# A change to a kernel

A Trainium2 kernel in raw Bass. Each change is traced through the code before it is run; then its result is given, and at the end why.

## The inputs

The reference program's inputs, by name, type and shape:

~~~text
x: float32 [50000, 64]
src: int32 [50000]
dst: int32 [50000]
edge_weight: float32 [50000]
edge_weight_n2: float32 [50000]
L0_gnn_W: float32 [64, 64]
L0_gnn_b: float32 [64]
L0_gnn_deg_coeff: float32 [2]
L0_gnn_coeff_param: float32 [3]
L0_gnn_scale_param: float32 [1]
L1_gnn_mW1: float32 [128, 128]
L1_gnn_mb1: float32 [128]
L1_gnn_mW2: float32 [128, 64]
L1_gnn_mb2: float32 [64]
L1_gnn_uW1: float32 [128, 128]
L1_gnn_ub1: float32 [128]
L1_gnn_uW2: float32 [128, 64]
L1_gnn_ub2: float32 [64]
~~~

## The kernel

This version passes the check below. Parts that the changes do not touch are left out, as marked.

~~~python
import concourse.bass as bass
from concourse import mybir
from contextlib import ExitStack
FP32 = mybir.dt.float32
INT32 = mybir.dt.int32
BF16 = mybir.dt.bfloat16
FP16 = mybir.dt.float16
ALU = mybir.AluOpType
ACT = mybir.ActivationFunctionType
AX = mybir.AxisListType
P = 128
N = 50000
E = 50000
D = 64
DH = 128
R = 8
BLOCK = P * R
BLOCKS = -(-N // BLOCK)
LAST_BASE = N - BLOCK
SLOTS = 8
ROUNDS = BLOCKS // SLOTS
G = 4
ESLOTS = 4
TILES = 392
GROUPS = TILES // G
# ... lines 26 to 36 left out
CHUNKS = -(-TILES // P)
# ... lines 38 to 43 left out
assert BLOCKS % SLOTS == 1 and SLOTS % 2 == 0 and GROUPS % 2 == 0 and TILES * P >= E and REST_E > 0
# ... lines 45 to 72 left out
def count(s, k, back=0, slots=0):
    return (slots or SLOTS) * k + s + 1 - back
def has(s, k, back, slots=0):
    return not isinstance(k, int) or count(s, k, back, slots) > 0
def rows_of(tab, base, r=R):
    return tab[bass.ds(base, P * r), :].rearrange("(p r) d -> p (r d)", r=r)
def build(nc, x, src, dst, edge_weight, edge_weight_n2, W, b, deg_coeff, coeff_param, scale_param,
          mW1, mb1, mW2, mb2, uW1, ub1, uW2, ub2, out):
    ctx = ExitStack()
    with ctx:
# ... lines 83 to 87 left out
        tabs["ends"] = table("ends", [2, TILES, P])
        tabs["rel"] = nc.dram_tensor("rel", [TILES, P], FP16, kind="Internal").ap()
        c = dict(
# ... lines 91 to 95 left out
            ident=sb("ident", [P, P]),
# ... lines 97 to 99 left out
            first_f=sb("first_f", [P, GROUPS, G]),
            in_window=sb("in_window", [P, WK]),
            in_span=sb("in_span", [P, SPAN], FP16),
            rel_col=sb("rel_col", [P, GROUPS, G]),
# ... lines 104 to 111 left out
            mw2=sb("mw2", [P, D]), mb2_row=sb("mb2_row", [P, D]),
# ... lines 113 to 115 left out
            edge_f=sb("edge_f", [P, 3, GROUPS, G]),
            edge_i=sb("edge_i", [P, 2, GROUPS, G], INT32),
            bank=[ctx.enter_context(nc.psum_tensor(f"bank{i}", [P, 512], FP32)) for i in range(8)],
# ... lines 119 to 129 left out
def prepare(nc, c, tabs, src, dst, edge_weight, edge_weight_n2, W, b, deg_coeff, coeff_param,
            scale_param, mW1, mb1, mW2, mb2, uW1, ub1, uW2, ub2):
    with ExitStack() as ctx:
# ... lines 133 to 143 left out
        at = sb("at", [P, 3, CHUNKS])
# ... lines 145 to 150 left out
        TC = GROUPS * G
# ... lines 152 to 169 left out
        with nc.Block() as block:
            @block.sync
            def _(sp):
# ... lines 173 to 184 left out
                for i in range(2):
                    sp.dma_start(tabs["ends"][i, 0:FULL * P, :].rearrange("(c q) e -> q c e", q=P),
                                 rows_f[:, i, 0:FULL, :]).then_inc(ends_stored, 16)
                    sp.dma_start(tabs["ends"][i, FULL * P:TILES, :],
# ... lines 189 to 196 left out
            def _(act):
# ... lines 198 to 205 left out
                mlps = [(c["mw1_odd"][0:D, :], mW1[D:2 * D, :]), (c["mw1_odd"][D:2 * D, :], mW1[0:D, :]), (c["mw1"][:], mW1), (c["mw2"][:], mW2), (c["uw1"][:], uW1), (c["uw2"][:], uW2),
# ... lines 207 to 209 left out
                for to, of in consts:
                    act.dma_start(to, of).then_inc(consts_loaded, 16)
                act.wait_ge(rows_loaded, 12 * 16)
                with nc.allow_non_contiguous_dma(reason="bias columns"):
                    for to, of in mlps:
                        act.dma_start(to, of).then_inc(mlps_loaded, 16)
# ... lines 216 to 220 left out
                nc.scalar.activation(soft[2][:], soft[1][:], ACT.Ln, bias=1.0).then_inc(soft_log, 1)
                act.wait_ge(mlps_loaded, 10 * 16)
            @block.gpsimd
            def _(pool):
# ... lines 225 to 231 left out
                steps.mark(nc.gpsimd.memset(c["ident"][:], 0.0))
# ... lines 233 to 239 left out
                nc.gpsimd.affine_select(out=c["ident"][:], in_=c["ident"][:], compare_op=ALU.not_equal,
# ... lines 241 to 251 left out
            def _(pe):
                pe.wait_ge(pool_made, 8)
                pe.wait_ge(rows_ready, 1)
                for i in range(4):
                    for ch in range(CHUNKS):
                        q = P if ch < FULL else LAST_T
                        last = nc.tensor.transpose(c["bank"][i][:, ch * P:ch * P + q],
                                                   rows_f[0:q, i, ch, :], c["ident"][0:q, 0:q])
                    last.then_inc(cols_done, 1)
                pe.wait_ge(first_ready, 1)
                pe.wait_ge(stats_clear, 3)
                for ch in range(CHUNKS):
                    q = P if ch < FULL else LAST_T
                    nc.tensor.transpose(c["bank"][4][0:1, ch * P:ch * P + q], first[0:q, ch:ch + 1],
                                        c["ident"][0:q, 0:q])
                    nc.tensor.transpose(c["bank"][7][0:1, ch * P:ch * P + q], at[0:q, 1, ch:ch + 1],
                                        c["ident"][0:q, 0:q])
                nc.tensor.matmul(c["bank"][5][0:1, 0:CHUNKS], ones_col[:], short[:], start=True,
                                 stop=True).then_inc(first_done, 1)
                pe.wait_ge(first_row_ready, 1)
                nc.tensor.matmul(c["bank"][6][:, 0:TC], c["ones_row"][:], first_row[:], start=True,
                                 stop=True).then_inc(first_spread, 1)
                pe.wait_ge(rel_ready, 1)
                for ch in range(CHUNKS):
                    q = P if ch < FULL else LAST_T
                    last = nc.tensor.transpose(c["bank"][5][:, ch * P:ch * P + q], rel_f[0:q, ch, :],
                                               c["ident"][0:q, 0:q])
                last.then_inc(rel_turned, 1)
            @block.vector
            def _(dve):
# ... lines 282 to 300 left out
                steps.link(nc.vector.tensor_scalar(at[:, 0, :], first_int[:, 1, :], float(LAST_AT), None, ALU.min))
                steps.mark(nc.vector.tensor_scalar(at[:, 1, :], at[:, 0, :], float(D), None, ALU.mult))
                steps.link(nc.vector.tensor_scalar(at[:, 2, :], at[:, 0, :], float(P), None, ALU.mult))
                nc.vector.tensor_scalar(short[:], greatest[:], WINDOW - 0.5, None, ALU.is_gt).then_inc(first_ready, 1)
                dve.wait_ge(first_done, 1)
                nc.vector.tensor_copy(first_row[:], c["bank"][4][0:1, 0:TC]).then_inc(first_row_ready, 1)
                steps.mark(nc.vector.tensor_copy(c["first_i"][:], c["bank"][4][0:1, 0:TC]))
                steps.mark(nc.vector.tensor_copy(c["at_i"][:], c["bank"][7][0:1, 0:TC]))
                steps.link(nc.vector.tensor_reduce(shorts[:], c["bank"][5][0:1, 0:CHUNKS], AX.X, ALU.add))
                steps.mark(nc.vector.tensor_scalar(c["near"][:], shorts[:], 0.5, None, ALU.is_lt))
                for q, ch in [(P, i) for i in range(FULL)] + [(LAST_T, FULL)]:
                    steps.mark(nc.vector.tensor_scalar(rel_rows[0:q, ch, :], rows_f[0:q, 1, ch, :], first[0:q, ch:ch + 1], CLIP,
                                                       ALU.subtract, ALU.min))
                    steps.mark(nc.vector.tensor_scalar(rel_f[0:q, ch, :], rows_f[0:q, 1, ch, :], at[0:q, 2, ch:ch + 1], CLIP,
# ... lines 315 to 322 left out
                for i in range(2):
                    steps.mark(nc.vector.tensor_copy(flat(ef[:, i, 0:GROUPS, :]), c["bank"][i][:, 0:TC]))
                    steps.mark(nc.vector.tensor_copy(flat(c["edge_i"][:, i, 0:GROUPS, :]), c["bank"][i][:, 0:TC]))
                steps.mark(nc.vector.tensor_copy(adj[:], c["bank"][2][:, 0:TC]))
                dve.wait_ge(consts_loaded, 6 * 16)
                steps.mark(nc.vector.tensor_scalar(soft[0][:, 0:TC], c["bank"][3][:, 0:TC], dc[:, 0:1], dc[:, 1:2],
                                                   ALU.mult, ALU.add))
# ... lines 330 to 333 left out
                steps.link(nc.vector.tensor_tensor(differ[:], flat(ef[:, 0, 0:GROUPS, :]),
                                                   flat(ef[:, 1, 0:GROUPS, :]), ALU.not_equal))
                steps.link(nc.vector.tensor_tensor(adj[:], adj[:], differ[:], ALU.mult))
                dve.wait_ge(mix_exp, 1)
                steps.link(nc.vector.tensor_reduce(cps[3][:, 1:2], cps[1][:], AX.X, ALU.add))
# ... lines 339 to 343 left out
                steps.link(nc.vector.scalar_tensor_tensor(soft[1][:], soft[0][:], 0.0, soft[2][:],
                                                          ALU.max, ALU.add))
                steps.mark(nc.vector.tensor_tensor(flat(ef[:, 2, 0:GROUPS, :]), adj[:], soft[1][:, 0:TC], ALU.mult))
                steps.link(nc.vector.tensor_scalar(c["mix"][:], cps[2][:], soft[1][:, TC:TC + 1], None, ALU.mult))
def rounds_of_blocks(eng, parts, slots=0, blocks=0):
    slots, blocks = slots or SLOTS, blocks or BLOCKS
    full = blocks // slots
    lag = -min(offset for offset, _ in parts)
    first = 1 + max(1, -(-lag // slots))
    def steps(k):
        for j in range(slots):
            for offset, part in parts:
                s, r = (j + offset) % slots, k + (j + offset) // slots
                if not isinstance(k, int) or 0 <= r * slots + s < blocks:
                    part(s, r)
    for k in range(first):
        steps(k)
    with eng.Fori(first, full) as k:
        steps(k)
    for k in range(full, full + first + 1):
        steps(k)
# ... lines 365 to 372 left out
class Slots:
    def __init__(self, nc, c, ctx, tag):
        self.nc, self.ctx, self.tag, self.all = nc, ctx, tag, c["sems"]
    def bufs(self, name, shape, n=SLOTS, dt=FP32):
        return [self.ctx.enter_context(self.nc.sbuf_tensor(f"{self.tag}_{name}{s}", shape, dt)) for s in range(n)]
# ... lines 378 to 381 left out
class LayerNorm:
    def __init__(self, nc, c, slots, h):
        self.nc, self.c, self.h = nc, c, h
        self.x, self.xc, self.sq = (slots.bufs(n, [P, R * D]) for n in ("x", "xc", "sq"))
        self.total, self.mean, self.ssq, self.std, self.rstd = (
            slots.bufs(n, [P, R]) for n in ("total", "mean", "ssq", "std", "rstd"))
# ... lines 388 to 392 left out
    def dve_total(self, dve, s, k):
        dve.wait_ge(self.x_in[s], 16 * (k + 1))
        self.nc.vector.tensor_reduce(self.total[s][:], rows(self.x[s][:]), AX.X,
                                     ALU.add).then_inc(self.total_ready, 1)
# ... lines 397 to 411 left out
    def dve_squares(self, dve, s, k):
        dve.wait_ge(self.sq_ready, count(s, k))
        self.nc.vector.tensor_reduce(self.ssq[s][:], rows(self.sq[s][:]), AX.X,
                                     ALU.add).then_inc(self.ssq_ready, 1)
    def act_std(self, act, s, k):
        act.wait_ge(self.ssq_ready, count(s, k))
        self.nc.scalar.activation(self.std[s][:], self.ssq[s][:], ACT.Sqrt, bias=self.c["eps_ln"][:, 0:1],
# ... lines 419 to 426 left out
def node_phase0(nc, c, tabs, x):
    with ExitStack() as ctx:
        slots = Slots(nc, c, ctx, "n0")
        h, hT, wh, part, x1 = (slots.bufs(n, [P, R * D]) for n in ("h", "hT", "wh", "part", "x1"))
# ... lines 431 to 438 left out
        def _(sp):
# ... lines 440 to 453 left out
            rounds_of_blocks(sp, [(-SLOTS, store), (0, load)])
# ... lines 455 to 458 left out
        def _(dve):
# ... lines 460 to 469 left out
            rounds_of_blocks(dve, [(-2, squares), (0, mean), (-2, normed)])
        @block.gpsimd
        def _(pool):
            def begin_x1(s, k):
# ... lines 474 to 477 left out
                nc.gpsimd.tensor_tensor(x1[s][:], part[s][:], ln.x[s][:], ALU.add).then_inc(x1_ready, 1)
            rounds_of_blocks(pool, [(-1, lambda s, k: ln.pool_centre(pool, s, k)), (-6, begin_x1)])
        @block.scalar
        def _(act):
            def copy_hT(s, k):
# ... lines 483 to 485 left out
                nc.scalar.copy(hT[s][:], turn_bank[s % 2][:]).then_inc(hT_ready, 1)
            def copy_wh(s, k):
# ... lines 488 to 490 left out
                nc.scalar.copy(wh[s][:], wh_bank[s % 2][:]).then_inc(wh_ready, 1)
# ... lines 492 to 494 left out
            rounds_of_blocks(act, [(-3, copy_hT), (-2, lambda s, k: ln.act_std(act, s, k)),
                                   (-1, lambda s, k: ln.act_square(act, s, k)), (-5, copy_wh)])
        @block.tensor
        def _(pe):
            def turn(s, k):
                pe.wait_ge(ln.h_ready, count(s, k))
                if has(s, k, 2):
                    pe.wait_ge(hT_ready, count(s, k, 2))
                for q in range(R // 2):
                    last = nc.tensor.transpose(turn_bank[s % 2][:, q * P:(q + 1) * P],
                                               h[s][:, q * 2 * D:(q + 1) * 2 * D], c["ident"][:])
                last.then_inc(turned, 1)
            def multiply(s, k):
                pe.wait_ge(hT_ready, count(s, k))
                if has(s, k, 2):
# ... lines 510 to 512 left out
                for q in range(R // 2):
                    last = nc.tensor.matmul(wh_bank[s % 2][:, q * P:(q + 1) * P], hT[s][:, q * P:(q + 1) * P],
                                            c["w_blk"][:], start=False, stop=q == R // 2 - 1)
                last.then_inc(wh_done, 1)
            rounds_of_blocks(pe, [(-3, turn), (-4, multiply)])
def node_phase1(nc, c, tabs):
    with ExitStack() as ctx:
        slots = Slots(nc, c, ctx, "n1")
        h = slots.bufs("h", [P, R * D])
# ... lines 522 to 526 left out
        def _(sp):
# ... lines 528 to 530 left out
                if base is LAST_BASE:
                    sp.wait_ge(stored[SLOTS - 1], 16 * k)
                sp.dma_start(rows_of(tabs["h1"], base), h[s][:]).then_inc(stored[s], 16)
            def load(s, k):
                if began(k):
                    sp.wait_ge(ln.xc_ready, count(s, k, SLOTS))
                sp.dma_start(ln.x[s][:], rows_of(tabs["x1"], base_of(s, k))).then_inc(ln.x_in[s], 16)
            rounds_of_blocks(sp, [(1 - SLOTS, store), (0, load)])
            for s in range(SLOTS):
                sp.wait_ge(stored[s], 16 * (ROUNDS + (s == 0)))
        @block.vector
        def _(dve):
            def normed(s, k):
                if began(k):
                    dve.wait_ge(stored[s], 16 * k)
                ln.dve_h(dve, s, k)
            rounds_of_blocks(dve, [(0, lambda s, k: ln.dve_total(dve, s, k)), (-3, lambda s, k: ln.dve_rstd(dve, s, k)),
                                   (0, lambda s, k: ln.dve_mean(dve, s, k)),
                                   (-2, lambda s, k: ln.dve_squares(dve, s, k)), (-3, normed)])
        @block.gpsimd
        def _(pool):
            nc.gpsimd.memset(c["agg"][:], 0.0).then_inc(agg_clear, 1)
            rounds_of_blocks(pool, [(0, lambda s, k: ln.pool_centre(pool, s, k))])
            pool.wait_ge(agg_clear, 1)
        @block.scalar
        def _(act):
            rounds_of_blocks(act, [(-2, lambda s, k: ln.act_std(act, s, k)), (0, lambda s, k: ln.act_square(act, s, k))])
def edge_phase(nc, c, tabs, layer):
    with ExitStack() as ctx:
        slots = Slots(nc, c, ctx, f"e{layer}")
        if layer == 0:
            near = far = EdgeBuffers(c, slots, layer)
        else:
            with ExitStack() as own:
                near = NearBuffers(c, Slots(nc, c, own, f"e{layer}"))
            far = EdgeBuffers(c, slots, layer)
        with nc.Block() as block:
            edge_programs(nc, block, c, tabs, near, far, layer)
def edge_programs(nc, block, c, tabs, near, far, layer):
    def both_ways(eng, close, apart):
        is_near = eng.value_load(c["near"][0:1, 0:1], min_val=0, max_val=1)
        with eng.If(is_near > 0):
            close()
        with eng.Else():
            apart()
    @block.sync
    def _(sp):
        def apart():
            edge_loads(nc, sp, c, tabs, far, layer, False)
            if layer == 1:
                for s in range(ESLOTS):
                    sp.wait_ge(far.added[s], 16 * G * -(-(GROUPS - s) // ESLOTS))
                sp.dma_start(c["agg"][:].rearrange("p (b d) -> p b d", d=D),
                             tabs["agg"][0:NB * P, :].rearrange("(b p) d -> p b d", p=P)).then_inc(far.numbers_in[0], 16)
                sp.wait_ge(far.numbers_in[0], 16 * (1 + -(-GROUPS // ESLOTS)))
        both_ways(sp, lambda: edge_loads(nc, sp, c, tabs, near, layer, True) if layer == 0 else near_sync(nc, sp, c, tabs, near),
                  apart)
    @block.gpsimd
    def _(pool):
        both_ways(pool, lambda: edge_pool(nc, pool, c, tabs, near, layer, True) if layer == 0 else near_pool(nc, pool, c, tabs, near),
                  lambda: edge_pool(nc, pool, c, tabs, far, layer, False))
    @block.vector
    def _(dve):
        both_ways(dve, lambda: edge_vector(nc, dve, c, near, layer, True) if layer == 0 else near_vector(nc, dve, c, near),
                  lambda: edge_vector(nc, dve, c, far, layer, False))
    @block.scalar
    def _(act):
        both_ways(act, lambda: edge_scalar(nc, act, c, near, layer, True) if layer == 0 else near_scalar(nc, act, c, near),
                  lambda: edge_scalar(nc, act, c, far, layer, False))
    @block.tensor
    def _(pe):
        both_ways(pe, lambda: edge_tensor(nc, pe, c, near, layer, True) if layer == 0 else near_tensor(nc, pe, c, near),
                  lambda: edge_tensor(nc, pe, c, far, layer, False))
class NearBuffers:
    def __init__(self, c, slots):
        def bufs(name, shape, n=ESLOTS, dt=FP32):
            return slots.bufs(f"near_{name}", shape, n, dt)
        self.rel = bufs("rel", [P, G * P], dt=FP16)
        self.window = bufs("window", [P, G, WK, D])
        self.ids = bufs("ids", [P, G], dt=INT32)
# ... lines 611 to 617 stand in the diff
        self.rel_in, self.window_in, self.source_in = (
            slots.sems(f"near_{n}", ESLOTS) for n in ("rel_in", "window_in", "source_in"))
        (self.ids_ready, self.to_edge_ready, self.to_node_ready, self.found, self.turned, self.endsT_ready, self.hid_done,
         self.hid_ready, self.mlp_done, self.msgs_ready, self.summed, self.agg_ready, self.waited, self.high_ready, self.left_ready, self.mid_ready, self.low_ready,
         self.sumsT_ready, self.flipped) = (
            slots.sem(f"near_{n}") for n in ("ids_ready", "to_edge_ready", "to_node_ready", "found", "turned", "endsT_ready",
                                             "hid_done", "hid_ready", "mlp_done", "msgs_ready", "summed", "agg_ready", "waited", "high_ready",
                                             "left_ready", "mid_ready", "low_ready", "sumsT_ready", "flipped"))
def near_sync(nc, sp, c, tabs, t):
    def load(s, k):
        if has(s, k, ESLOTS, ESLOTS):
            sp.wait_ge(t.to_edge_ready, WK * count(s, k, ESLOTS, ESLOTS))
        sp.dma_start(t.rel[s][:], tabs["rel"][bass.ds((ESLOTS * k + s) * G, G), :].rearrange("t e -> (t e)")
                     .partition_broadcast(P)).then_inc(t.rel_in[s], 16)
        _, firsts = nc.values_load_multi_w_load_instructions(
            c["first_i"][0:1, bass.ds((ESLOTS * k + s) * G, G)], engines=(mybir.EngineType.SP,), min_val=0,
            max_val=ROWS - WINDOW, skip_runtime_bounds_check_because=CLAMPED)
        if has(s, k, ESLOTS, ESLOTS):
            sp.wait_ge(t.found, count(s, k, ESLOTS, ESLOTS))
        for j in range(G):
            sp.dma_start(t.window[s][:, j].rearrange("p w d -> p (w d)"),
                         rows_of(tabs["h1"], firsts[j], WK)).then_inc(t.window_in[s], 16)
    rounds_of_blocks(sp, [(0, load)], ESLOTS, GROUPS)
def near_pool(nc, pool, c, tabs, t):
    def gather(s, k):
        pool.wait_ge(t.ids_ready, count(s, k, 0, ESLOTS))
        if has(s, k, ESLOTS, ESLOTS):
            pool.wait_ge(t.turned, count(s, k, ESLOTS, ESLOTS))
        pool.sem_inc(t.waited, 1)
        for j in range(G):
            pool.indirect_dma_start(
                out=t.source[s][:, j, :], out_offset=None, in_=tabs["h1"],
                in_offset=bass.IndirectOffsetOnAxis(ap=t.ids[s][:, j:j + 1], axis=0)).then_inc(t.source_in[s], 16)
    rounds_of_blocks(pool, [(0, gather)], ESLOTS, GROUPS)
def near_vector(nc, dve, c, t):
    bank = c["bank"]
    def ids(s, k):
        if has(s, k, ESLOTS, ESLOTS):
            dve.wait_ge(t.source_in[s], 16 * G * k)
        nc.vector.tensor_copy(t.ids[s][:], c["edge_i"][:, 0, bass.ds(ESLOTS * k + s, 1), :].rearrange("p a j -> p (a j)")
                              ).then_inc(t.ids_ready, 1)
    def to_edge(s, k, w):
        if w == 0:
            dve.wait_ge(t.rel_in[s], 16 * (k + 1))
            if has(s, k, 2, ESLOTS):
                dve.wait_ge(t.found, count(s, k, 2, ESLOTS))
        nc.vector.tensor_scalar(t.to_edge[s % 2][:, w, :], t.rel[s][:], c["in_window"][:, w:w + 1], None,
                                ALU.is_equal).then_inc(t.to_edge_ready, 1)
    def to_node(s, k, pair):
        if pair == 0 and has(s, k, 2, ESLOTS):
            dve.wait_ge(t.summed, 2 * count(s, k, 2, ESLOTS))
        for j in (pair, pair + 1):
            nc.vector.tensor_scalar(t.to_node[s % 2][:, j, :], c["in_span"][:],
                                    c["rel_col"][:, bass.ds(ESLOTS * k + s, 1), j:j + 1].rearrange("p a j -> p (a j)"), None,
# ... lines 672 to 678 stand in the diff
        nc.vector.tensor_tensor(t.left[s % 2][:], t.msgs[s % 2][:], t.parts[s % 2][:, 0], ALU.subtract).then_inc(t.left_ready, 1)
    def low(s, k):
        dve.wait_ge(t.mid_ready, count(s, k, 0, ESLOTS))
        nc.vector.tensor_tensor(t.parts[s % 2][:, 2], t.left[s % 2][:], t.parts[s % 2][:, 1], ALU.subtract).then_inc(t.low_ready, 1)
    places = {}
    def place(s, k):
        places[s] = nc.values_load_multi_w_load_instructions(
            c["at_i"][0:1, bass.ds((ESLOTS * k + s) * G, G)], engines=(mybir.EngineType.DVE,), min_val=0,
            max_val=LAST_AT * D, skip_runtime_bounds_check_because=CLAMPED)[1]
    def add(s, k, j):
        if j % 2 == 0:
            dve.wait_ge(t.flipped, 2 * count(s, k, 1, ESLOTS) + j // 2 + 1)
        if j > 0 or has(s, k, 1, ESLOTS):
            dve.wait_ge(t.agg_ready, G * count(s, k, 1, ESLOTS) + j)
        here = c["agg"][:, bass.ds(places[s][j], AB * D)].rearrange("p (b d) -> p b d", d=D)
        sums = bank[6 + j // 2][:].rearrange("p (b h d) -> p b h d", h=2, d=D)[:, :, j % 2, :]
# ... lines 695 to 711 stand in the diff
            act.wait_ge(t.mlp_done, count(s, k, 2, ESLOTS))
        nc.scalar.activation(t.hid[s % 2][:], bank[2][:], ACT.Relu, bias=c["mb1_col"][:, 0:1]).then_inc(t.hid_ready, 1)
    def high(s, k):
        act.wait_ge(t.msgs_ready, count(s, k, 0, ESLOTS))
        if has(s, k, 2, ESLOTS):
            act.wait_ge(t.summed, 2 * count(s, k, 2, ESLOTS))
        nc.scalar.copy(t.parts[s % 2][:, 0], t.msgs[s % 2][:]).then_inc(t.high_ready, 1)
    def mid(s, k):
        act.wait_ge(t.left_ready, count(s, k, 0, ESLOTS))
        nc.scalar.copy(t.parts[s % 2][:, 1], t.left[s % 2][:]).then_inc(t.mid_ready, 1)
    def copy_sums(s, k):
        for pair in range(G // 2):
            act.wait_ge(t.summed, 2 * count(s, k, 1, ESLOTS) + pair + 1)
# ... lines 725 to 731 stand in the diff
        pe.wait_ge(t.to_edge_ready, WK * count(s, k, 0, ESLOTS))
        pe.wait_ge(t.window_in[s], 16 * G * (k + 1))
        if has(s, k, 2, ESLOTS):
            pe.wait_ge(t.endsT_ready, count(s, k, 2, ESLOTS))
        for pair in range(0, G, 2):
            for w in range(WK):
                for j in (pair, pair + 1):
                    half = j % 2 * D
                    last = nc.tensor.matmul(bank[s % 2][half:half + D, j * P:(j + 1) * P], t.window[s][:, j, w, :],
                                            t.to_edge[s % 2][:, w, j * P:(j + 1) * P], start=w == 0, stop=w == WK - 1)
        last.then_inc(t.found, 1)
    def turn(s, k):
        pe.wait_ge(t.source_in[s], 16 * G * (k + 1))
# ... lines 745 to 770 stand in the diff
        pe.wait_ge(t.to_node_ready, G * count(s, k, 0, ESLOTS))
        pe.wait_ge(t.high_ready, count(s, k, 0, ESLOTS))
        pe.wait_ge(t.mid_ready, count(s, k, 0, ESLOTS))
        pe.wait_ge(t.low_ready, count(s, k, 0, ESLOTS))
        if has(s, k, 1, ESLOTS):
            pe.wait_ge(t.sumsT_ready, 2 * count(s, k, 1, ESLOTS))
        for pair in range(G // 2):
            for part in range(3):
                for half in range(2):
                    last = nc.tensor.matmul(bank[4 + pair][half * D:(half + 1) * D, :], t.parts[s % 2][:, part, 2 * pair + half, :],
                                            t.to_node[s % 2][:, 2 * pair + half, :], start=part == 0, stop=part == 2)
            last.then_inc(t.summed, 1)
    def flip(s, k):
        for pair in range(G // 2):
            pe.wait_ge(t.sumsT_ready, 2 * count(s, k, 1, ESLOTS) + pair + 1)
            if has(s, k, 1, ESLOTS):
                pe.wait_ge(t.agg_ready, G * count(s, k, 1, ESLOTS))
            for b in range(AB):
# ... lines 789 to 795 stand in the diff
            return slots.bufs(name, shape, ESLOTS, dt)
        self.src_at = layer
        self.dst_at = 1 - layer
        self.owners = bufs("owners", [P, G * P])
        if layer == 0:
            self.targets = bufs("targets", [P, G * P])
            self.window = bufs("window", [P, G, WK, D])
            self.window_row = bufs("window_row", [P, G, WK])
            self.onehot = bufs("onehot", [P, G, WK, P])
        self.ids = bufs("ids", [P, 2, G], INT32)
        self.ef = bufs("ef", [P, 3, G])
        self.ends = bufs("ends", [P, G, 2, D])
        self.same = bufs("same", [P, G * (G + 1) // 2, P], BF16)
        self.later = bufs("later", [P, G])
        self.trashed = bufs("trashed", [P, 2, G])
        self.to = bufs("to", [P, G], INT32)
        self.msgs, self.sums = bufs("msgs", [P, G, D]), bufs("sums", [P, G, D])
        self.parts, self.left = bufs("parts", [P, 3, G, D], BF16), bufs("left", [P, G, D])
        if layer == 0:
            self.prod, self.sq = bufs("prod", [P, G, D]), bufs("sq", [P, G, 2, D])
            self.dot, self.norm2, self.norm = bufs("dot", [P, G]), bufs("norm2", [P, G, 2]), bufs("norm", [P, G, 2])
            self.small = bufs("small", [P, 7, G])
        else:
            self.endsT, self.hid = bufs("endsT", [P, G * P]), bufs("hid", [P, G * P])
        self.numbers_in, self.window_in = (slots.sems(n, ESLOTS) for n in ("numbers_in", "window_in"))
        self.gathered, self.added = c["gathered"][layer], c["added"][layer]
        (self.onehot_ready, self.found, self.found_ready, self.same_ready, self.ids_ready, self.to_ready,
         self.msgs_ready, self.summed, self.sums_ready, self.steps, self.waited, self.row_ready,
         self.ef_ready, self.apart_ready, self.away_ready, self.zeroed,
         self.high_ready, self.left_ready, self.mid_ready, self.low_ready) = (
            slots.sem(n) for n in ("onehot_ready", "found", "found_ready", "same_ready", "ids_ready", "to_ready",
                                   "msgs_ready", "summed", "sums_ready", "steps", "waited", "row_ready",
                                   "ef_ready", "apart_ready", "away_ready", "zeroed",
                                   "high_ready", "left_ready", "mid_ready", "low_ready"))
        if layer == 0:
            self.norm2_ready, self.norm_ready = (
                slots.sem(n) for n in ("norm2_ready", "norm_ready"))
        else:
            self.turned, self.endsT_ready, self.hid_done, self.hid_ready, self.mlp_done = (
                slots.sem(n) for n in ("turned", "endsT_ready", "hid_done", "hid_ready", "mlp_done"))
        self.ends_used = self.msgs_ready if layer == 0 else self.turned
    def numbers(self, eng, s, k, near):
        eng.wait_ge(self.numbers_in[s], 16 * (2 if near else 1) * (k + 1))
    def all_gathered(self, eng, s, k, near):
        eng.wait_ge(self.gathered[s], 16 * G * (1 if near else 2) * (k + 1))
def same_block(j, i):
    return j * G - j * (j - 1) // 2 + (i - j)
def edge_loads(nc, sp, c, tabs, t, layer, near):
    table = tabs["wh" if layer == 0 else "h1"]
    def numbers(s, k, end):
        return tabs["ends"][end, bass.ds((ESLOTS * k + s) * G, G), :].rearrange("t e -> (t e)").partition_broadcast(P)
    def load(s, k):
        if has(s, k, ESLOTS, ESLOTS):
            sp.wait_ge(t.same_ready, G * count(s, k, ESLOTS, ESLOTS))
            if near:
                sp.wait_ge(t.onehot_ready, count(s, k, ESLOTS, ESLOTS))
        sp.dma_start(t.owners[s][:], numbers(s, k, layer)).then_inc(t.numbers_in[s], 16)
        if not near:
            return
        if layer == 0:
            sp.dma_start(t.targets[s][:], numbers(s, k, 1)).then_inc(t.numbers_in[s], 16)
        if has(s, k, ESLOTS, ESLOTS):
            sp.wait_ge(t.found, count(s, k, ESLOTS, ESLOTS))
        for j in range(G):
            first = sp.value_load(c["first_i"][0:1, bass.ds((ESLOTS * k + s) * G + j, 1)], min_val=0,
                                  max_val=ROWS - WINDOW)
            sp.dma_start(t.window[s][:, j].rearrange("p w d -> p (w d)"),
                         rows_of(table, first, WK)).then_inc(t.window_in[s], 16)
    def clear(s, k):
        sp.dma_start(rows_of(tabs["agg"], (ESLOTS * k + s) * G * P, G), c["zeros"][:, 0:G * D]).then_inc(t.zeroed, 16)
    if layer == 0:
        sp.dma_start(rows_of(tabs["agg"], ROWS - SPARE * P, SPARE), c["zeros"][:]).then_inc(t.zeroed, 16)
        sp.wait_ge(t.zeroed, 16)
    clears = layer == 0 and not near
    rounds_of_blocks(sp, [(0, load)] + [(0, clear)] * clears, ESLOTS, GROUPS)
    if clears:
        sp.wait_ge(t.zeroed, 16 * (1 + GROUPS))
def edge_pool(nc, pool, c, tabs, t, layer, near):
    gathered_tab, added_tab = (tabs["wh"], tabs["x1"]) if layer == 0 else (tabs["h1"], tabs["agg"])
    def gather(s, k):
        pool.wait_ge(t.ids_ready, count(s, k, 0, ESLOTS))
        if has(s, k, ESLOTS, ESLOTS):
            pool.wait_ge(t.ends_used, count(s, k, ESLOTS, ESLOTS))
        pool.sem_inc(t.waited, 1)
        for j in range(G):
            for end, at in ((0, t.src_at), (1, t.dst_at))[:1 if near else 2]:
                pool.indirect_dma_start(
                    out=t.ends[s][:, j, at, :], out_offset=None, in_=gathered_tab,
                    in_offset=bass.IndirectOffsetOnAxis(ap=t.ids[s][:, end, j:j + 1], axis=0),
                ).then_inc(t.gathered[s], 16)
    def scatter(s, k):
# ... lines 887 to 893 left out
        for j in range(G):
            pool.indirect_dma_start(
                out=added_tab, out_offset=bass.IndirectOffsetOnAxis(ap=t.to[s][:, j:j + 1], axis=0),
                in_=t.sums[s][:, j, :], in_offset=None, compute_op=ALU.add).then_inc(t.added[s], 16)
    rounds_of_blocks(pool, [(0, gather), (-3, scatter)], ESLOTS, GROUPS)
    for s in range(ESLOTS):
        pool.wait_ge(t.added[s], 16 * G * -(-(GROUPS - s) // ESLOTS))
def edge_vector(nc, dve, c, t, layer, near):
# ... lines 902 to 904 left out
    def ahead(s, k):
        if has(s, k, ESLOTS, ESLOTS):
            t.all_gathered(dve, s, k - 1, near)
        nc.vector.tensor_copy(t.ids[s][:], of_group(c["edge_i"], s, k)).then_inc(t.ids_ready, 1)
# ... lines 909 to 911 left out
        nc.vector.tensor_tensor(
            t.window_row[s][:], group.unsqueeze(2).to_broadcast([P, G, WK]),
            c["in_window"][:, :].unsqueeze(1).to_broadcast([P, G, WK]), ALU.add).then_inc(t.row_ready, 1)
        dve.wait_ge(t.row_ready, count(s, k, 0, ESLOTS))
        t.numbers(dve, s, k, near)
        if has(s, k, ESLOTS, ESLOTS):
# ... lines 918 to 921 left out
    def match(s, k):
        if has(s, k, ESLOTS, ESLOTS):
# ... lines 924 to 928 left out
        if has(s, k, ESLOTS, ESLOTS):
# ... lines 930 to 939 left out
    def compare(s, k):
# ... lines 941 to 944 left out
        for j in range(G):
            steps.mark(nc.vector.scalar_tensor_tensor(
                t.prod[s][:, j], t.ends[s][:, j, 0, :], 1.0, t.ends[s][:, j, 1, :], ALU.mult, ALU.mult,
                accum_out=t.dot[s][:, j:j + 1]))
        assert steps.made == dot_steps
    def weigh(s, k):
# ... lines 951 to 959 left out
        steps.link(nc.vector.tensor_tensor(a[:, 6, :], a[:, 4, :], a[:, 5, :], ALU.add))
        steps.link(nc.vector.tensor_tensor(a[:, 0, :], a[:, 6, :], t.ef[s][:, 2, :], ALU.mult))
        nc.vector.tensor_tensor(t.msgs[s][:], t.ends[s][:, :, 1, :], a[:, 0, :].unsqueeze(2).to_broadcast([P, G, D]),
                                ALU.mult).then_inc(t.msgs_ready, 1)
        assert steps.made == weigh_steps
    def bias(s, k):
        dve.wait_ge(t.mlp_done, count(s, k, 0, ESLOTS))
        nc.vector.tensor_tensor(t.msgs[s][:], c["bank"][4 + s % 2][:, 0:G * D].rearrange("p (j d) -> p j d", d=D),
                                c["mb2_row"][:, :].unsqueeze(1).to_broadcast([P, G, D]),
                                ALU.add).then_inc(t.msgs_ready, 1)
    def leave(s, k):
        dve.wait_ge(t.high_ready, count(s, k, 0, ESLOTS))
        nc.vector.tensor_tensor(t.left[s][:], t.msgs[s][:], t.parts[s][:, 0], ALU.subtract).then_inc(t.left_ready, 1)
    def low(s, k):
        dve.wait_ge(t.mid_ready, count(s, k, 0, ESLOTS))
        nc.vector.tensor_tensor(t.parts[s][:, 2], t.left[s][:], t.parts[s][:, 1], ALU.subtract).then_inc(t.low_ready, 1)
    def address(s, k):
# ... lines 977 to 982 left out
        if has(s, k, ESLOTS, ESLOTS):
            dve.wait_ge(t.added[s], 16 * G * k)
        nc.vector.tensor_tensor(t.to[s][:], t.trashed[s][:, 1, :], owner, ALU.add).then_inc(t.to_ready, 1)
    if layer == 0:
        parts = [(-3, leave), (0, ahead), (-3, low), (-1, match), (-2, compare), (-2, address), (-2, weigh)]
    else:
        parts = [(-3, low), (0, ahead), (-1, match), (-2, address), (-2, bias), (-2, leave)]
    rounds_of_blocks(dve, parts, ESLOTS, GROUPS)
def edge_scalar(nc, act, c, t, layer, near):
    bank = c["bank"]
    def found(s, k):
        act.wait_ge(t.found, count(s, k, 0, ESLOTS))
        if has(s, k, ESLOTS, ESLOTS):
            act.wait_ge(t.ends_used, count(s, k, ESLOTS, ESLOTS))
        nc.scalar.copy(t.ends[s][:, :, t.dst_at, :],
                       bank[s % 2][:, 0:G * D].rearrange("p (j d) -> p j d", d=D)).then_inc(t.found_ready, 1)
    def norms(s, k):
# ... lines 1000 to 1002 left out
        if has(s, k, ESLOTS, ESLOTS):
            act.wait_ge(t.msgs_ready, count(s, k, ESLOTS, ESLOTS))
        for j in range(G):
            for end in range(2):
                nc.scalar.activation(t.sq[s][:, j, end, :], t.ends[s][:, j, end, :], ACT.Square,
# ... lines 1008 to 1010 left out
    def copy_ends(s, k):
        act.wait_ge(t.turned, count(s, k, 0, ESLOTS))
        nc.scalar.copy(t.endsT[s][:], bank[s % 2][:]).then_inc(t.endsT_ready, 1)
    def relu(s, k):
        act.wait_ge(t.hid_done, count(s, k, 0, ESLOTS))
        nc.scalar.activation(t.hid[s][:], bank[2 + s % 2][:], ACT.Relu,
                             bias=c["mb1_col"][:, 0:1]).then_inc(t.hid_ready, 1)
    def high(s, k):
        act.wait_ge(t.msgs_ready, count(s, k, 0, ESLOTS))
        if has(s, k, ESLOTS, ESLOTS):
            act.wait_ge(t.summed, count(s, k, ESLOTS, ESLOTS))
        nc.scalar.copy(t.parts[s][:, 0], t.msgs[s][:]).then_inc(t.high_ready, 1)
    def mid(s, k):
        act.wait_ge(t.left_ready, count(s, k, 0, ESLOTS))
        nc.scalar.copy(t.parts[s][:, 1], t.left[s][:]).then_inc(t.mid_ready, 1)
    def sums(s, k):
        act.wait_ge(t.summed, count(s, k, 0, ESLOTS))
        if has(s, k, ESLOTS, ESLOTS):
            act.wait_ge(t.added[s], 16 * G * k)
        nc.scalar.copy(t.sums[s][:].rearrange("p j d -> p (j d)"), bank[6 + s % 2][:, 0:G * D]).then_inc(t.sums_ready, 1)
    if layer == 0:
        parts = [(-3, mid), (-2, norms), (-3, sums)] + [(-1, found)] * near + [(-2, high)]
    else:
        parts = [(-3, sums), (-1, copy_ends), (-2, high), (-1, relu), (-2, mid)]
    rounds_of_blocks(act, parts, ESLOTS, GROUPS)
def edge_tensor(nc, pe, c, t, layer, near):
    bank = c["bank"]
    def bank_free(s, k):
        if has(s, k, 2, ESLOTS):
            pe.wait_ge(t.found_ready if layer == 0 else t.endsT_ready, count(s, k, 2, ESLOTS))
    def find(s, k):
# ... lines 1042 to 1044 left out
        for j in range(G):
            for w in range(WK):
                window, onehot = t.window[s][:, j, w, :], t.onehot[s][:, j, w, :]
                if layer == 0:
                    last = nc.tensor.matmul(bank[s % 2][:, j * D:(j + 1) * D], onehot, window,
                                            start=w == 0, stop=w == WK - 1)
                else:
                    last = nc.tensor.matmul(bank[s % 2][0:D, j * P:(j + 1) * P], window, onehot,
                                            start=w == 0, stop=w == WK - 1)
        last.then_inc(t.found, 1)
    def turn(s, k):
# ... lines 1056 to 1058 left out
        for j in range(G):
            if near:
                last = nc.tensor.matmul(bank[s % 2][D:2 * D, j * P:(j + 1) * P], t.ends[s][:, j, t.src_at, :],
                                        c["ident"][:], start=True, stop=True)
            else:
                last = nc.tensor.transpose(bank[s % 2][:, j * P:(j + 1) * P],
                                           t.ends[s][:, j].rearrange("p w d -> p (w d)"), c["ident"][:])
        last.then_inc(t.turned, 1)
    def hidden(s, k):
        pe.wait_ge(t.endsT_ready, count(s, k, 0, ESLOTS))
        if has(s, k, 2, ESLOTS):
            pe.wait_ge(t.hid_ready, count(s, k, 2, ESLOTS))
        nc.tensor.matmul(bank[2 + s % 2][:], c["mw1"][:], t.endsT[s][:], start=True,
                         stop=True).then_inc(t.hid_done, 1)
    def message(s, k):
        pe.wait_ge(t.hid_ready, count(s, k, 0, ESLOTS))
        if has(s, k, 2, ESLOTS):
            pe.wait_ge(t.msgs_ready, count(s, k, 2, ESLOTS))
        for j in range(G):
            last = nc.tensor.matmul(bank[4 + s % 2][:, j * D:(j + 1) * D], t.hid[s][:, j * P:(j + 1) * P],
                                    c["mw2"][:], start=True, stop=True)
        last.then_inc(t.mlp_done, 1)
    def sums(s, k):
# ... lines 1082 to 1085 left out
        if has(s, k, 2, ESLOTS):
            pe.wait_ge(t.sums_ready, count(s, k, 2, ESLOTS))
        for i in range(G):
            for j in range(i + 1):
                for part in range(3):
                    last = nc.tensor.matmul(bank[6 + s % 2][:, i * D:(i + 1) * D], t.same[s][:, same_block(j, i), :],
                                            t.parts[s][:, part, j, :], start=j == 0 and part == 0,
                                            stop=j == i and part == 2)
        last.then_inc(t.summed, 1)
    if layer == 0:
        parts = [(-3, sums)] + [(0, find)] * near
    else:
        parts = [(-3, sums)] + [(-1, find)] * near + [(-1, turn), (-2, message), (-1, hidden)]
    rounds_of_blocks(pe, parts, ESLOTS, GROUPS)
def node_phase2(nc, c, tabs, out):
    with ExitStack() as ctx:
        slots = Slots(nc, c, ctx, "n2")
        H = BLOCK // 2
        tail = N - (BLOCKS - 1) * BLOCK
        assert tail % R == 0
        x1, res = slots.bufs("x1", [P, R, D], 4), slots.bufs("res", [P, R, D], 4)
        hs = slots.bufs("hs", [P, R, 2, D])
        hsT, hid = slots.bufs("hsT", [P, BLOCK], 2), slots.bufs("hid", [P, R, P], 2)
        h1_in, x1_in, stored = slots.sems("h1_in"), slots.sems("x1_in", 4), slots.sems("stored", 4)
        beside_ready, x1_biased, turned, low_ready, high_ready, hid_done, hid_ready, mlp_done, res_ready = (
            slots.sem(n) for n in ("beside_ready", "x1_biased", "turned", "low_ready", "high_ready", "hid_done", "hid_ready",
                                   "mlp_done", "res_ready"))
        bank = c["bank"]
# ... lines 1114 to 1118 left out
        def _(sp):
# ... lines 1120 to 1133 left out
            def load_x1(s, k):
                i, r = fours(s, k)
                if has(s, k, 4):
# ... lines 1137 to 1139 left out
            rounds_of_blocks(sp, [(-6, store), (0, load), (-3, load_x1)])
# ... lines 1141 to 1143 left out
        def _(pool):
            def bias(s, k):
                i, r = fours(s, k)
                pool.wait_ge(x1_in[i], 16 * (r + 1))
                nc.gpsimd.tensor_tensor(x1[i][:], x1[i][:], c["ub2_row"][:, :].unsqueeze(1).to_broadcast([P, R, D]),
                                        ALU.add).then_inc(x1_biased, 1)
            rounds_of_blocks(pool, [(0, bias)])
        def earlier(eng, sem, s, k, per=1):
            if has(s, k, 2):
                eng.wait_ge(sem, per * count(s, k, 2))
        @block.scalar
        def _(act):
            def low(s, k):
                act.wait_ge(turned, count(s, k))
                earlier(act, hid_done, s, k)
                nc.scalar.copy(hsT[s % 2][:, 0:H], bank[0][:]).then_inc(low_ready, 1)
            def relu(s, k):
                act.wait_ge(hid_done, count(s, k))
                earlier(act, mlp_done, s, k)
                for i in range(2):
                    nc.scalar.activation(hid[s % 2][:, :, i * P // 2:(i + 1) * P // 2].rearrange("h r p -> h p r"),
                                         hid_bank[s % 2][i][:].rearrange("h (p r) -> h p r", r=R), ACT.Relu,
                                         bias=c["ub1_col"][:, 0:1]).then_inc(hid_ready, 1)
            rounds_of_blocks(act, [(-1, low), (-2, relu)])
        @block.vector
        def _(dve):
# ... lines 1170 to 1174 left out
            def high(s, k):
                dve.wait_ge(turned, count(s, k))
                earlier(dve, hid_done, s, k)
                nc.vector.tensor_copy(hsT[s % 2][:, H:2 * H], bank[1][:]).then_inc(high_ready, 1)
            def result(s, k):
# ... lines 1180 to 1182 left out
                if has(s, k, 4):
                    dve.wait_ge(stored[i], 16 * r)
                nc.vector.tensor_tensor(res[i][:], bank[6 + s % 2][:].rearrange("p (r d) -> p r d", d=D), x1[i][:],
                                        ALU.add).then_inc(res_ready, 1)
            rounds_of_blocks(dve, [(-1, high), (0, beside), (-3, result)])
        @block.tensor
        def _(pe):
            def turn(s, k):
                pe.wait_ge(beside_ready, count(s, k))
                pe.wait_ge(h1_in[s], 16 * (k + 1))
                if has(s, k, 1):
                    pe.wait_ge(low_ready, count(s, k, 1))
                    pe.wait_ge(high_ready, count(s, k, 1))
                for r in range(R):
                    last = nc.tensor.transpose(bank[r // 4][:, (r % 4) * P:(r % 4 + 1) * P],
                                               hs[s][:, r].rearrange("p w d -> p (w d)"), c["ident"][:])
                last.then_inc(turned, 1)
            def first(s, k):
# ... lines 1201 to 1203 left out
                for i in range(2):
                    last = nc.tensor.matmul(hid_bank[s % 2][i][:], c["uw1"][:], hsT[s % 2][:, i * H:(i + 1) * H],
                                            start=True, stop=True)
                last.then_inc(hid_done, 1)
            def second(s, k):
                pe.wait_ge(hid_ready, 2 * count(s, k))
                earlier(pe, res_ready, s, k)
                for r in range(R):
                    last = nc.tensor.matmul(bank[6 + s % 2][:, r * D:(r + 1) * D], hid[s % 2][:, r, :], c["uw2"][:],
                                            start=True, stop=True)
                last.then_inc(mlp_done, 1)
            rounds_of_blocks(pe, [(-1, turn), (-2, first), (-3, second)])
# ... lines 1216 to 1233 left out
~~~

## The check

Each version is built for the chip and then run in the instruction-level simulator with its race detector on. The run must end, and the outputs must be finite and agree with the reference within bounds. A version can fail by a data race, a semaphore race, a deadlock, NaN or inf, wrong values, a read of memory that it has not written, or a refusal by the build. The simulator fills memory that was never written with NaN and refuses most reads of bytes that still belong to an earlier tile.

## Change 1, to the kernel above

~~~diff
--- before.py
+++ after.py
@@ -611,7 +611,7 @@
         self.source = bufs("source", [P, G, D])
         self.to_edge = bufs("to_edge", [P, WK, G * P], 2)
         self.to_node = bufs("to_node", [P, G, SPAN], 2, BF16)
-        self.endsT, self.hid = bufs("endsT", [P, G * P], 2), bufs("hid", [P, G * P], 2)
+        self.endsT, self.hid = bufs("endsT", [P, G * P]), bufs("hid", [P, G * P], 2)
         self.msgs, self.left = bufs("msgs", [P, G, D], 2), bufs("left", [P, G, D], 2)
         self.parts = bufs("parts", [P, 3, G, D], 2, BF16)
         self.sumsT = bufs("sumsT", [P, G // 2, SPAN], 2)
@@ -672,7 +672,7 @@
                                     ALU.is_equal).then_inc(t.to_node_ready, 1)
     def bias(s, k):
         dve.wait_ge(t.mlp_done, count(s, k, 0, ESLOTS))
-        nc.vector.tensor_tensor(t.msgs[s % 2][:], bank[3][:, 0:G * D].rearrange("p (j d) -> p j d", d=D),
+        nc.vector.tensor_tensor(t.msgs[s % 2][:], bank[3][:, s % 2 * G * D:(s % 2 + 1) * G * D].rearrange("p (j d) -> p j d", d=D),
                                 c["mb2_row"][:, :].unsqueeze(1).to_broadcast([P, G, D]), ALU.add).then_inc(t.msgs_ready, 1)
     def leave(s, k):
         dve.wait_ge(t.high_ready, count(s, k, 0, ESLOTS))
@@ -695,17 +695,17 @@
         nc.vector.tensor_tensor(here, sums, here, ALU.add).then_inc(t.agg_ready, 1)
     def of(part, i):
         return lambda s, k: part(s, k, i)
-    rounds_of_blocks(dve, [(-6, place), (-6, of(add, 0)), (-1, of(to_edge, 0)), (-6, of(add, 1)), (-4, bias), (-6, of(add, 2)),
-                           (-4, of(to_node, 0)), (-6, of(add, 3)), (-4, leave), (-4, of(to_node, 2)), (-1, of(to_edge, 1)),
-                           (-1, of(to_edge, 2)), (0, ids), (-4, low)], ESLOTS, GROUPS)
+    rounds_of_blocks(dve, [(-12, place), (-12, of(add, 0)), (-8, bias), (-12, of(add, 1)), (-8, of(to_node, 0)),
+                           (-12, of(add, 2)), (-8, leave), (-12, of(add, 3)), (-8, of(to_node, 2)), (0, ids), (-8, low),
+                           (-2, of(to_edge, 0)), (-2, of(to_edge, 1)), (-2, of(to_edge, 2))], ESLOTS, GROUPS)
 def near_scalar(nc, act, c, t):
     bank = c["bank"]
     def copy_ends(s, k):
         act.wait_ge(t.turned, count(s, k, 0, ESLOTS))
         act.wait_ge(t.found, count(s, k, 0, ESLOTS))
-        if has(s, k, 2, ESLOTS):
-            act.wait_ge(t.hid_done, count(s, k, 2, ESLOTS))
-        nc.scalar.copy(t.endsT[s % 2][:], bank[s % 2][:]).then_inc(t.endsT_ready, 1)
+        if has(s, k, ESLOTS, ESLOTS):
+            act.wait_ge(t.hid_done, count(s, k, ESLOTS, ESLOTS))
+        nc.scalar.copy(t.endsT[s][:], bank[s % 2][:]).then_inc(t.endsT_ready, 1)
     def relu(s, k):
         act.wait_ge(t.hid_done, count(s, k, 0, ESLOTS))
         if has(s, k, 2, ESLOTS):
@@ -725,7 +725,7 @@
             if has(s, k, 2, ESLOTS):
                 act.wait_ge(t.flipped, 2 * count(s, k, 2, ESLOTS))
             nc.scalar.copy(t.sumsT[s % 2][:, pair, :], bank[4 + pair][:]).then_inc(t.sumsT_ready, 1)
-    rounds_of_blocks(act, [(-4, relu), (-4, high), (-4, mid), (-5, copy_sums), (-2, copy_ends)], ESLOTS, GROUPS)
+    rounds_of_blocks(act, [(-10, copy_sums), (-8, high), (-4, copy_ends), (-8, mid), (-6, relu)], ESLOTS, GROUPS)
 def near_tensor(nc, pe, c, t):
     bank = c["bank"]
     def find(s, k):
@@ -745,26 +745,25 @@
         if has(s, k, 2, ESLOTS):
             pe.wait_ge(t.endsT_ready, count(s, k, 2, ESLOTS))
         for j in range(G):
-            if j % 2:
-                last = nc.tensor.transpose(bank[s % 2][0:D, j * P:(j + 1) * P], t.source[s][:, j, :], c["ident"][:])
-            else:
-                last = nc.tensor.matmul(bank[s % 2][D:2 * D, j * P:(j + 1) * P], t.source[s][:, j, :], c["ident"][:],
-                                        start=True, stop=True)
+            half = D - j % 2 * D
+            last = nc.tensor.matmul(bank[s % 2][half:half + D, j * P:(j + 1) * P], t.source[s][:, j, :], c["ident"][:],
+                                    start=True, stop=True)
         last.then_inc(t.turned, 1)
     def hidden(s, k):
         pe.wait_ge(t.endsT_ready, count(s, k, 0, ESLOTS))
         if has(s, k, 1, ESLOTS):
             pe.wait_ge(t.hid_ready, count(s, k, 1, ESLOTS))
-        ends, to = (a.rearrange("p (j h e) -> p j h e", h=2, e=P) for a in (t.endsT[s % 2][:], bank[2][:]))
+        ends, to = (a.rearrange("p (j h e) -> p j h e", h=2, e=P) for a in (t.endsT[s][:], bank[2][:]))
         for half, weights in enumerate((c["mw1"], c["mw1_odd"])):
             last = nc.tensor.matmul(to[:, :, half, :], weights[:], ends[:, :, half, :], start=True, stop=True)
         last.then_inc(t.hid_done, 1)
     def message(s, k):
         pe.wait_ge(t.hid_ready, count(s, k, 0, ESLOTS))
-        if has(s, k, 1, ESLOTS):
-            pe.wait_ge(t.msgs_ready, count(s, k, 1, ESLOTS))
+        if has(s, k, 2, ESLOTS):
+            pe.wait_ge(t.msgs_ready, count(s, k, 2, ESLOTS))
         for j in range(G):
-            last = nc.tensor.matmul(bank[3][:, j * D:(j + 1) * D], t.hid[s % 2][:, j * P:(j + 1) * P], c["mw2"][:],
+            at = (s % 2 * G + j) * D
+            last = nc.tensor.matmul(bank[3][:, at:at + D], t.hid[s % 2][:, j * P:(j + 1) * P], c["mw2"][:],
                                     start=True, stop=True)
         last.then_inc(t.mlp_done, 1)
     def sums(s, k):
@@ -789,7 +788,7 @@
                 last = nc.tensor.transpose(bank[6 + pair][:, b * P:(b + 1) * P], t.sumsT[s % 2][:, pair, b * P:(b + 1) * P],
                                            c["ident"][:])
             last.then_inc(t.flipped, 1)
-    rounds_of_blocks(pe, [(-6, flip), (-4, message), (-5, sums), (-2, find), (-2, turn), (-3, hidden)], ESLOTS, GROUPS)
+    rounds_of_blocks(pe, [(-9, sums), (-11, flip), (-7, message), (-3, find), (-3, turn), (-5, hidden)], ESLOTS, GROUPS)
 class EdgeBuffers:
     def __init__(self, c, slots, layer):
         def bufs(name, shape, dt=FP32):
~~~

### Trace

**1. The diff, hunk by hunk.**
- Hunk 1: near `endsT` goes from 2 to `ESLOTS` = 4 buffers of `[P, G*P]` fp32.
- Hunk 2: DVE `bias` reads `bank[3]` columns `s%2*256` to `(s%2+1)*256` instead of 0:256.
- Hunk 3: new DVE offsets: `place`/`add` -12, `bias`/`to_node`/`leave`/`low` -8, `to_edge` -2, `ids` 0. `copy_ends` writes `endsT[s]` and waits on `hid_done` four groups back.
- Hunk 4: new ACT offsets: `copy_sums` -10, `high` -8, `copy_ends` -4, `mid` -8, `relu` -6.
- Hunk 5: `turn` uses a matmul against `ident` for every j. `hidden` reads `endsT[s]`. `message` writes `bank[3][:, at:at+D]` with `at = (s%2*G+j)*D` and waits on `msgs_ready` two groups back instead of one.
- Hunk 6: new PE offsets: `sums` -9, `flip` -11, `message` -7, `find`/`turn` -3, `hidden` -5.

**2. Notation and loop cover.** For group g = 4k+s, `count(s,k,back,ESLOTS)` = g+1-back. At step n = 4k+j a part with offset o handles group n+o. GROUPS = 98 and `full` = 24.
- DVE: lag 12, `first` = 4. The `Fori` runs k = 4..23, so n = 16..95. The lowest group is 4 and the highest 95. The tail runs k = 24..28, n up to 115, and `add` of group 97 falls at n = 109.
- PE: lag 11, `first` = 4, `flip(97)` at n = 108.
- ACT: lag 10, `first` = 4, `copy_sums(97)` at n = 107.

All 98 groups are emitted, and no group inside `Fori` is low enough for `has` to be wrongly true.

**3. Space.** `endsT` grows by 2 × 2 KiB per partition. The near buffers sit in `own`, which closes before `far` is allocated. The total cannot be formed from the printed lines.

**4. `endsT` ring of four.** `copy_ends(g)` waits `hid_done >= g-3`, so `hidden(g-4)`, the last reader of slot s, has finished. `hidden(g)` waits `endsT_ready >= g+1`. Both directions are ordered. Banks 0 and 1 stay guarded by `endsT_ready >= g-1` in `find` and `turn`.

**5. `turn`.** For j even `half` = 64, and for j odd `half` = 0, the same partitions as before. `find` uses `j % 2 * D`, the opposite half. The matmul computes `source.T @ ident`, with the [128, 64] operand stationary and a [64, 128] output, which is the transpose. Each `start=True` clears written-bits on the quadrants where `find` wrote other columns. `find(g)` is emitted before `turn(g)`, and the Trainium skill, "PSUM — Partial Sum Buffer", states that matmuls start and complete in program order and that the clear leaves data in place. The `find` groups are complete by then, so values are unchanged.

**6. Does any wait point at a later step?** The step of each producer, for group g:
- `to_edge` g+2 needs `found >= g-1`, from `find(g-2)` at g+1.
- `find`/`turn` g+3 need `to_edge` (g+2) and `copy_ends(g-2)` (g+2).
- `copy_ends` g+4, `hidden` g+5 (needs `relu(g-1)` at g+5), `relu` g+6 (needs `hidden(g)` and `message(g-2)`, both g+5), `message` g+7 (needs `bias(g-2)` at g+6).
- At g+8 DVE runs `bias`, `leave`, `low`, while ACT runs `high` before `mid`. The chain bias → high → leave → mid → low fits both orders.
- `high(g)` and `to_node(g)` need `sums(g-2)` at g+7.
- `sums` g+9 needs `copy_sums(g-1)` at g+9. That part is first in the ACT step and waits only on `sums(g-1)` (g+8) and `flip(g-3)` (g+8).
- `flip` g+11 needs `copy_sums(g)` (g+10) and `agg_ready >= 4g`, from `add(g-1)` at g+11 on DVE. That `add` needs `flip(g-1)` at g+10, and the `bias` between the adds needs `message` from the step before.
- On SP, `load(g)` needs `to_edge(g-4)` and `find(g-4)`. On Pool, `gather(g)` needs `ids(g)` and `turn(g-4)`.

Within one step PE waits on ACT and DVE, and those wait on PE only for earlier steps. No cycle appears. `place` and `add` keep a shared offset, so `places[s]` is filled first.

**7. `bank[3]`, by address.** `message(g)` waits `msgs_ready >= g-1`, so `bias(g-2)`, the reader of the same half, is complete. `bias(g)` waits `mlp_done >= g+1`. The same columns are never touched unordered. The matmuls are single groups with `start=True, stop=True`, so cleared bits do no harm. The highest column is (4+3)·64+64 = 512, inside the bank.

**8. `bank[3]`, by bank.** Does anything keep `message(g)` on PE away from `bias(g-1)` on DVE? Both belong to step n = g+7, and both cover all 128 partitions of `bank[3]`. The removed line `pe.wait_ge(t.msgs_ready, count(s, k, 1, ESLOTS))` did this. What PE has waited for before `message(g)`:
- - `sums(g-2)`: `to_node_ready`, `high_ready`, `mid_ready`, `low_ready` of group g-2, which DVE and ACT produced in step n-1.
- `hid_ready >= g+1`: `relu(g)`, the last ACT part of step n-1.
- `sumsT_ready` of group g-3: `copy_sums`, the first ACT part of step n, ahead of `high(g-1)`, so it carries nothing about `bias(g-1)`.
- `flip(g-4)`: `agg_ready >= 4(g-4)`, from `add(g-5, 0..3)`. These run at DVE step g-5+12 = n.

The last item decides it. DVE step n runs `place, add0, bias, add1, to_node, add2, leave, add3`, with `add` on group n-12 = g-5 and `bias` on group n-8 = g-1. So `bias(g-1)` sits between `add(g-5,0)` and `add(g-5,1)` on the DVE queue, and `message(g)` follows `flip(g-4)`, which waits for `add(g-5,3)` to complete. The same page gives the VectorE queue as strict FIFO, and `leave(g-1)`, before `add3`, waits `high_ready >= g`, while `high(g-1)` waits `msgs_ready >= g`. That is a true completion chain: bias(g-1) → high(g-1) → DVE wait → add3 → `agg_ready` → PE. In the steady state the conflict is closed.

**9. The first trips.** The chain needs `flip(g-4)` to exist and to carry its `agg_ready` wait, which requires g-4 ≥ 1, so g ≥ 5. Take g = 1, step n = 8. `sums(-1)` and `flip(-3)` are skipped. `message(1)` waits `hid_ready >= 2`. `has(1,0,2)` gives count 0, so there is no `msgs_ready` wait. Its predecessors on PE are `message(0)`, `find(4)`, `turn(4)`, `hidden(2)`, and their DVE dependency is `to_edge(4)` at step 6. `bias(0)` waits only `mlp_done >= 1`. So the DVE read of `bank[3][:, 0:256]` in `bias(0)` and the PE writes of `bank[3][:, 256:512]` in `message(1)` are unordered. The same holds for g = 2, 3, 4. For g = 4, `flip(0)` has no `agg_ready` wait, and `sums(2)` reaches only `bias(2)`, not `bias(3)`. The PSUM page states that two engines on one bank and quadrant collide even on disjoint columns, so guarding must be by bank and not by address.

**10. Remaining buffers.** `msgs[s%2]`: `bias(g)` follows `low(g-2)` on DVE, which waited on `mid(g-2)`; `mid(g-2)` waited on `leave(g-2)`, and that on `high(g-2)`. `left[s%2]`: `low(g-2)` waited on `mid(g-2)`, and `leave(g)` waits on `high(g)`, which waited on `sums(g-2)`, which waited on `low(g-2)`. `parts`: `high(g)` waits `summed >= 2(g-1)`, and `mid`, `low` follow through `leave`. `sumsT[s%2]`: `flipped >= 2(g-1)`. In `sums`, pair 1 writes bank 5 while ACT reads bank 4. These close.

**11. Weighing.** No deadlock, wrong value or unwritten read follows from the printed lines. The one fault is the missing order between `bias(g-1)` and `message(g)` on `bank[3]` for g = 1 to 4, first at `message(1)` against `bias(0)`. The columns are disjoint, so the finding depends on the conflict being counted per bank, and on the near branch being taken. The forecast is a PSUM bank conflict reported as a data race.

Verdict before the run: it fails with a data race (chance of passing: 22 in 100).

### Result

The version failed with a data race.

~~~text
PsumBankConflict: PSUM bank conflict (core 0): PE WRITE(bank3) and the earlier DVE READ(bank3) both use PSUM bank 3, partitions 0-31, and nothing orders them: the earlier instruction is DVE instruction #3116 and engine PE is only synchronized with DVE instructions through #3111.
Prior Instruction I-10203 : DVE TensorTensor wait:S[e1_near_mlp_done]>=1 out=[dt.float32@e1_near_msgs0_set:[[256, 128], [1, 256]]] in=[dt.float32@bank3_set:[[512, 128], [1, 256]], dt.float32@mb2_row_set:[[64, 128], [0, 4], [1, 64]]] op=AluOpType.add  update:S[e1_near_msgs_ready]++1
Current Instruction I-12783 :  PE Matmult wait:S[e1_near_hid_ready]>=2 out=[dt.float32@bank3_set+256:[[512, 128], [1, 64]]] in=[dt.float32@mw2_set:[[64, 128], [1, 64]], dt.float32@e1_near_hid1_set:[[512, 128], [1, 128]]] start_tensor_calc=True stop_tensor_calc=True tile_size=(128, 128) tile_position=(0, 0) 
~~~

## Trying a fix

Step 9 found this fault. I-10203, DVE #3116, with `mlp_done>=1`, is `bias(0)`; I-12783, with `hid_ready>=2` and output `bank3+256`, is `message(1)`. PE is synchronized with DVE only through #3111. The two-back wait guards columns; the bank needs one back. No spare bank exists.

~~~diff
--- before.py
+++ after.py
@@ -760,6 +760,6 @@
     def message(s, k):
         pe.wait_ge(t.hid_ready, count(s, k, 0, ESLOTS))
-        if has(s, k, 2, ESLOTS):
-            pe.wait_ge(t.msgs_ready, count(s, k, 2, ESLOTS))
+        if has(s, k, 1, ESLOTS):
+            pe.wait_ge(t.msgs_ready, count(s, k, 1, ESLOTS))
         for j in range(G):
             at = (s % 2 * G + j) * D
~~~

Now `message(g)` starts only after `bias(g-1)`, and `bias(g)` already waits for `message(g)`, so `bank[3]` alternates from group 1 on. The new wait cannot close a cycle: `bias(g-1)` needs `message(g-1)` and an `add` whose `flip` is a PE step earlier. The uncounted increment, of `bias(g)`, comes after the wait. The other near banks are guarded by whole groups. The remaining risk is a second fault that the early stop hid. Chance of passing: 90 in 100.

The patched version passed the check.

The run confirms that waiting one group back in `message` removes the reported conflict and leaves none that the check finds; the patched version was not run on a chip. This cures the fault. It gives up the two-back allowance, so the column halves of `bank[3]` no longer let `message(g)` overlap `bias(g-1)`. The four `endsT` buffers, the new offsets and the matmuls in `turn` stay. The printed near parts show no other place to mend.

## Why change 1 failed

The deciding rule is in the Trainium skill, "PSUM — Partial Sum Buffer": two engines on one bank and quadrant collide even on disjoint columns. Before the change, `pe.wait_ge(t.msgs_ready, count(s, k, 1, ESLOTS))` protected `bank[3]`.

On a chip, if the two accesses overlap in time, that page gives a `PSUM_COLLISION` error and mostly wrong read data (not run).

The trace in hindsight. Step 9 decided it. The result settles both doubts of step 11: the conflict is counted per bank, and the near branch is taken (`e1_near_` names). Step 3 rested on left-out lines, and the build found space. The conflicts for groups 2 to 4 hold on recount but were not reached, since the check of the failing version stopped at group 1. The chain of step 8 also holds on recount, but no run tested it alone: in the patched version the direct wait orders every group from 1 on.

To carry over. When one PSUM bank is split into column halves and a wait is relaxed from one group back to two, check that any two engines' accesses to the same quadrant of that bank, reads and writes alike, remain ordered. Where the order comes through another part of the pipeline, check the first trips, where that part is skipped.
